# A change to a kernel

A Trainium2 kernel in raw Bass. Each change is traced through the code before it is run; then its result is given, and at the end why.

## The inputs

The reference program's inputs, by name, type and shape:

~~~text
L0_attn_query: float32 [16, 1024, 512]
L0_attn_key_param: float32 [1, 32, 512]
L0_attn_Wq: float32 [512, 512]
L0_attn_bq: float32 [512]
L0_attn_Wk: float32 [512, 512]
L0_attn_bk: float32 [512]
L0_attn_Wv: float32 [512, 512]
L0_attn_bv: float32 [512]
L0_attn_Wo: float32 [512, 512]
L0_attn_bo: float32 [512]
L0_ffn_Win: float32 [512, 64]
L0_ffn_bin_: float32 [64]
L0_ffn_W1: float32 [64, 16]
L0_ffn_b1: float32 [64, 16]
L0_ffn_W2: float32 [64, 16]
L0_ffn_b2: float32 [64]
L0_ffn_Wout: float32 [64, 512]
L0_ffn_bout: float32 [512]
~~~

## The kernel

This version passes the check below. Parts that the changes do not touch are left out, as marked.

~~~python
from contextlib import ExitStack
import concourse.bass as bass
from concourse import mybir
F32 = mybir.dt.float32
F32R = mybir.dt.float32r
BF16 = mybir.dt.bfloat16
I32 = mybir.dt.int32
ALU = mybir.AluOpType
ACT = mybir.ActivationFunctionType
AX = mybir.AxisListType
P = 128
GROUP = 4
UNROLL = 16
LOWEST = -3.0e38
EPS = 1e-5
LAG_X = 0
LAG_SCORE = 1
LAG_SIDE = 2
LAG_STEP = 3
LAG_COUNT = 4
LAG_CHECK = 8
LAG_PROB = 9
LAG_VALUE = 24
LAG_WO = 25
LAG_NORM1 = 26
LAG_Y = 27
LAG_YT = 28
LAG_S = 29
LAG_HINGE = 32
LAG_OUT = 36
LAG_NORM2 = 37
LAG_FINAL = 38
FILL = 3
def build_kernel(nc, query, key_param, Wq, bq, Wk, bk, Wv, bv, Wo, bo,
                 Win, bin_, W1, b1, W2, b2, Wout, bout, out):
    B, L, D = query.shape
    S = key_param.shape[1]
    M, INNER = W1.shape
    HD = Wq.shape[1]
    E = 32
    H = HD // E
    C = D // P
    TILES = B * L // P
    KH = M * INNER // P
    HPC = P // S
    SCALE = 1.0 / float(E) ** 0.5
    TOP = 8
    assert D == HD == H * S == 512 and E == S == 32 and M * 2 == P and TILES % UNROLL == 0
    HALF = L // H
# ... lines 50 to 53 left out
    with ExitStack() as ctx:
        def sb(name, shape, dt=F32):
            return ctx.enter_context(nc.sbuf_tensor(name, shape, dt))
        def sem(name):
            return ctx.enter_context(nc.semaphore(name))
        XR, RR, YR, OR, UR, HR = 2, 2, 16, 2, 8, 2
        x_sb = sb("x_sb", [P, XR, D])
        xr_sb = sb("xr_sb", [P, RR, D])
        xT_hi = sb("xT_hi", [P, C, P], F32R)
        xT_lo = sb("xT_lo", [P, C, P], F32R)
# ... lines 64 to 69 left out
        above = sb("above", [P, D])
        side = sb("side", [P, D], BF16)
# ... lines 72 to 84 left out
        oT_hi = sb("oT_hi", [P, C, P], F32R)
        oT_lo = sb("oT_lo", [P, C, P], F32R)
# ... lines 87 to 93 left out
        y_sb = sb("y_sb", [P, YR, D])
        yT = sb("yT", [P, C, P])
        s_sb = sb("s_sb", [P, 2, GROUP * P])
        hinge = sb("hinge", [P, HR, GROUP * P])
# ... lines 98 to 106 left out
        A_hi = sb("A_hi", [P, C, D], F32R)
        A_lo = sb("A_lo", [P, C, D], F32R)
        Wo_hi = sb("Wo_hi", [P, C, D], F32R)
        Wo_lo = sb("Wo_lo", [P, C, D], F32R)
        V_blk = sb("V_blk", [P, H, P])
        bias_rows = sb("bias_rows", [P, D], F32R)
        pick_c = sb("pick_c", [P, P], F32R)
        pick_bo = sb("pick_bo", [P, P], F32R)
        WinD = sb("WinD", [P, C, 2, M])
        WoutD = sb("WoutD", [P, D])
        bout_bc = sb("bout_bc", [P, D])
        bin2 = sb("bin2", [P, 1])
        w1c = sb("w1c", [P, KH])
        b1c = sb("b1c", [P, KH])
        w2c = sb("w2c", [P, KH])
        b2c = sb("b2c", [P, 1])
        ident = sb("ident", [P, P])
# ... lines 124 to 129 left out
        rest = cum[:].rearrange("p h k -> p (h k)").rearrange("p (a s) -> p a s", s=S)
        ranked = top8[:].rearrange("p h k -> p (h k)").rearrange("p (a s) -> p a s", s=S)
        ones_s = sb("ones_s", [P, S])
        tau_some = sb("tau_some", [P, HPC])
        Wk_sb, Wv_sb, Wq_sb, Wo_sb = (y_sb[:, n * C:(n + 1) * C, :] for n in range(4))
        A_f, WqT = (u_flat[:, n * C * D:(n + 1) * C * D].rearrange("p (c n) -> p c n", c=C) for n in range(2))
        kp_sb, c_full, bo_row, bv_row = (
            hinge[0:S, 0, :], hinge[0:1, 1, :], s_sb[0:1, 0, :], s_sb[0:1, 1, :])
        K_blk = acc[:, 0, :].rearrange("p (c n) -> p c n", c=C)
        bk_c = sb("bk_c", [P, C])
        bq_c = sb("bq_c", [P, C])
        ones_row = sb("ones_row", [1, P])
        kpT4, keysT4 = (r.rearrange("p (c n) -> p c n", c=C) for r in (acc[:, 1, :], o_sb[:, 0, :]))
        banks = [ctx.enter_context(nc.psum_tensor(f"bank{i}", [P, 512], F32)) for i in range(8)]
        xT_ps, z_ps, uT_ps, v_ps, o_ps, ys_ps, f_ps = (
            banks[0], [banks[1], banks[2]], banks[3], banks[4], banks[5], banks[6], banks[7])
        s_x = [sem(f"s_x{i}") for i in range(XR)]
        s_store = [sem(f"s_store{i}") for i in range(OR)]
        s_xT, s_xhi, s_xlo = sem("s_xT"), sem("s_xhi"), sem("s_xlo")
        s_score, s_top, s_cum, s_cand, s_tau = sem("s_score"), sem("s_top"), sem("s_cum"), sem("s_cand"), sem("s_tau")
        s_u1, s_above, s_side, s_sums, s_sumc, s_twice, s_inv, s_step = (
            sem("s_u1"), sem("s_above"), sem("s_side"), sem("s_sums"), sem("s_sumc"), sem("s_twice"),
            sem("s_inv"), sem("s_step"))
        s_count2 = sem("s_count2")
        s_differs, s_opens, s_openr, s_checked = (
            sem("s_differs"), sem("s_opens"), sem("s_openr"), sem("s_checked"))
        s_u, s_uT, s_p, s_v, s_ohi, s_olo, s_o = (
            sem("s_u"), sem("s_uT"), sem("s_p"), sem("s_v"), sem("s_ohi"), sem("s_olo"), sem("s_o"))
        s_xr = [sem(f"s_xr{i}") for i in range(RR)]
        s_r1, s_mean1, s_var1, s_ve1, s_rstd1, s_shift1 = (
            sem("s_r1"), sem("s_mean1"), sem("s_var1"), sem("s_ve1"), sem("s_rstd1"), sem("s_shift1"))
        s_y, s_yb, s_yT, s_yTc, s_s = sem("s_y"), sem("s_yb"), sem("s_yT"), sem("s_yTc"), sem("s_s")
        s_sc = sem("s_sc")
        s_hinge, s_acc = sem("s_hinge"), sem("s_acc")
        s_f, s_r2, s_mean2, s_var2 = sem("s_f"), sem("s_r2"), sem("s_mean2"), sem("s_var2")
        s_foldc, s_folds = sem("s_foldc"), sem("s_folds")
        s_ve2, s_rstd2, s_shift2, s_final = sem("s_ve2"), sem("s_rstd2"), sem("s_shift2"), sem("s_final")
        s_const, s_wload, s_smm, s_sev, s_ready = (
            sem("s_const"), sem("s_wload"), sem("s_smm"), sem("s_sev"), sem("s_ready"))
        s_zero, s_blk, s_c = sem("s_zero"), sem("s_blk"), sem("s_c")
        block = ctx.enter_context(nc.Block())
        SLOTS = TILES + FILL * UNROLL
        def slots(eng, slot, head=FILL, total=SLOTS):
            for turn in range(head):
                for j in range(UNROLL):
                    slot(turn, j)
            with eng.Fori(head, TILES // UNROLL) as turn:
                for j in range(UNROLL):
                    slot(turn, j)
            for turn in range(TILES // UNROLL, total // UNROLL):
                for j in range(UNROLL):
                    slot(turn, j)
        def in_range(turn, j, lag):
            return not isinstance(turn, int) or 0 <= turn * UNROLL + j - lag < TILES
        def so_far(turn, j, lag):
            n = turn * UNROLL + j - lag + 1
            return min(max(n, 0), TILES) if isinstance(n, int) else n
        def pair_place(turn, i):
            return (turn + i // UNROLL) % 2 * (H * C * P)
        def turns_of(turn, j, lag, ring):
            return turn * (UNROLL // ring) + (j - lag) // ring
        def batches(turn, j, half):
            lead = j - LAG_PROB
            if lead % GROUP < 2 and in_range(turn, j, LAG_PROB):
                yield lead - lead % GROUP, 2 * (lead % GROUP) + half
        def u_of(i):
            return u_sb[:, i // GROUP % 2, :, i % GROUP, :]
        def by_head(row):
            return row.rearrange("p (h s) -> p h s", h=H)
        def group_of(turn, i):
            return turn * (UNROLL // GROUP) + i // GROUP
        WLOADS = 23
        FILLS = 14 + S
        CONSTS = FILLS + 6
        @block.sync
        def _(sp):
            loads = [
                (kp_sb, key_param[0]),
                (Wk_sb, Wk.rearrange("(c p) n -> p c n", p=P)),
                (bk_c[:], bk.rearrange("(c p) -> p c", p=P)),
                (Wv_sb, Wv.rearrange("(c p) n -> p c n", p=P)),
                (bv_row, bv.rearrange("(a d) -> a d", a=1)),
                (Wq_sb, Wq.rearrange("(c p) n -> p c n", p=P)),
                (bq_c[:], bq.rearrange("(c p) -> p c", p=P)),
                (Wo_sb, Wo.rearrange("(c p) n -> p c n", p=P)),
                (bo_row, bo.rearrange("(a d) -> a d", a=1)),
                (WinD[:, :, 0, :], Win.rearrange("(c p) m -> p c m", p=P)),
                (WinD[:, :, 1, :], Win.rearrange("(c p) m -> p c m", p=P)),
                (bout_bc[:], bout.rearrange("(a d) -> a d", a=1).broadcast_to([P, D])),
                (b2c[0:M, :], b2.rearrange("(m a) -> m a", a=1)),
            ]
            for j in range(2):
                half = slice(j * M, (j + 1) * M)
                loads += [
                    (WoutD[half, :], Wout),
                    (bin2[half, :], bin_.rearrange("(m a) -> m a", a=1)),
                    (w1c[half, :], W1[:, j * KH:(j + 1) * KH]),
                    (b1c[half, :], b1[:, j * KH:(j + 1) * KH]),
                    (w2c[half, :], W2[:, j * KH:(j + 1) * KH]),
                ]
            sp.wait_ge(s_zero, 1)
            for dst, src in loads:
                sp.dma_start(dst, src, allow_slow_non_contiguous=True).then_inc(s_wload, 16)
            assert len(loads) == WLOADS
            LAG_STORE = LAG_FINAL + 2
            def slot(turn, j):
                base = turn * UNROLL
                if in_range(turn, j, 0):
                    tile = x_tiles[turn, j]
                    if not isinstance(turn, int) or base + j >= XR:
                        sp.wait_ge(s_xT, base + j - XR + 1)
                    sp.dma_start(x_sb[:, j % XR, :], tile).then_inc(s_x[j % XR], 16)
                if in_range(turn, j, LAG_NORM1):
                    i = j - LAG_NORM1
                    halves = [x_rows[turn + i // H, i % H, half] for half in range(2)]
                    if not isinstance(turn, int) or base + i >= RR:
                        sp.wait_ge(s_r1, base + i - RR + 1)
                    for half in range(2):
                        sp.dma_start(xr_sb[half * HALF:(half + 1) * HALF, i % RR, :], halves[half]).then_inc(s_xr[i % RR], 16)
                if in_range(turn, j, LAG_STORE):
                    i = j - LAG_STORE
                    halves = [out_rows[turn + i // H, i % H, half] for half in range(2)]
                    sp.wait_ge(s_final, base + i + 1)
                    for half in (1, 0):
                        sp.dma_start(halves[half], o_sb[half * HALF:(half + 1) * HALF, i % OR, :]).then_inc(
                                         s_store[i % OR], 16)
            slots(sp, slot)
            for r in range(OR):
                sp.wait_ge(s_store[r], 32 * (TILES // OR))
        @block.gpsimd
        def _(pool):
            nc.gpsimd.memset(b2c[:], 0.0).then_inc(s_zero, 1)
            nc.gpsimd.memset(ident[:], 0.0).then_inc(s_const, 1)
            nc.gpsimd.memset(go_on[:], 1.0).then_inc(s_const, 1)
            nc.gpsimd.memset(ones_s[:], 1.0).then_inc(s_const, 1)
            nc.gpsimd.memset(K_blk, 0.0).then_inc(s_const, 1)
            nc.gpsimd.memset(V_blk[:], 0.0).then_inc(s_const, 1)
            nc.gpsimd.memset(bias_rows[:].bitcast(F32), 0.0).then_inc(s_const, 1)
            nc.gpsimd.memset(pick_c[:].bitcast(F32), 0.0).then_inc(s_const, 1)
            nc.gpsimd.memset(pick_bo[:].bitcast(F32), 0.0).then_inc(s_const, 1)
            nc.gpsimd.memset(ones_row[:], 1.0).then_inc(s_const, 1)
            nc.gpsimd.memset(minus_half[:], -0.5).then_inc(s_const, 1)
            nc.gpsimd.memset(eps[:], EPS).then_inc(s_const, 1)
            nc.gpsimd.memset(per_row[:], -1.0 / D).then_inc(s_const, 1)
            nc.gpsimd.memset(per_row_sq[:], -1.0 / D ** 1.5).then_inc(s_const, 1)
            for k in range(S):
                nc.gpsimd.memset(rank_inv[:, k:k + 1], 1.0 / (k + 1)).then_inc(s_const, 1)
            nc.gpsimd.memset(ones_col[:], 1.0).then_inc(s_const, 1)
            pool.wait_ge(s_const, FILLS)
            nc.gpsimd.memset(go_on[:, :, 0:1], 0.0).then_inc(s_const, 1)
            for n, (pick, row) in enumerate(((pick_c, 0), (pick_c, E), (pick_bo, 2 * E), (pick_bo, 3 * E))):
                pool.wait_ge(s_const, FILLS + 1 + n)
                nc.gpsimd.memset(pick[row:row + 1, :].bitcast(F32), 1.0).then_inc(s_const, 1)
            pool.wait_ge(s_const, FILLS + 5)
            nc.gpsimd.affine_select(out=ident[:], in_=ident[:], compare_op=ALU.not_equal, fill=1.0,
                                    base=0, pattern=[[-1, P]], channel_multiplier=1).then_inc(s_const, 1)
            pool.wait_ge(s_wload, 16 * WLOADS)
            pool.wait_ge(s_const, CONSTS)
            def mean(t0, par, s_rows, total, s_mean, minus_mean, shift_sq, s_shift):
                if not isinstance(t0, int) or t0 >= 3:
                    pool.wait_ge(s_shift, t0 - 2)
                pool.wait_ge(s_rows, t0)
                nc.gpsimd.tensor_tensor(shift_sq[:, par:par + 1], total[:, par:par + 1], per_row_sq[:],
                                        ALU.mult).then_inc(s_mean, 1)
                nc.gpsimd.tensor_tensor(minus_mean[:, par:par + 1], total[:, par:par + 1], per_row[:],
                                        ALU.mult).then_inc(s_mean, 1)
            def norm(t0, par, s_var, var, s_ve, ve, s_mean, minus_mean, s_rstd, rstd, s_shift, shift, s_used):
                if not isinstance(t0, int) or t0 >= 2:
                    pool.wait_ge(s_rstd, t0 - 1)
                pool.wait_ge(s_var, t0)
                nc.gpsimd.tensor_tensor(ve[:], var[:, par:par + 1], eps[:], ALU.add).then_inc(s_ve, 1)
                if not isinstance(t0, int) or t0 >= 3:
                    pool.wait_ge(s_used, t0 - 2)
                    pool.wait_ge(s_shift, t0 - 2)
                pool.wait_ge(s_ve, t0)
                nc.gpsimd.tensor_tensor(rstd[:, par:par + 1], ve[:], minus_half[:], ALU.pow).then_inc(s_rstd, 1)
                pool.wait_ge(s_mean, 2 * t0)
                pool.wait_ge(s_rstd, t0)
                nc.gpsimd.tensor_tensor(shift[:, par:par + 1], minus_mean[:, par:par + 1], rstd[:, par:par + 1],
                                        ALU.mult).then_inc(s_shift, 1)
            def fold(s_in, t1, row, s_out):
                halves = by_head(row[:]).rearrange("p h (a s) -> p h a s", a=2)
                pool.wait_ge(s_in, t1)
                nc.gpsimd.tensor_tensor(halves[:, :, 0, :], halves[:, :, 0, :], halves[:, :, 1, :],
                                        ALU.add).then_inc(s_out, 1)
            def slot(turn, j):
                base = turn * UNROLL
# ... lines 317 to 321 left out
                    i = j - LAG_FINAL
                    norm(base + i + 1, i % 2, s_var2, var2, s_ve2, ve2, s_mean2, minus_mean2, s_rstd2, rstd2,
                         s_shift2, shift2, s_final)
                if in_range(turn, j, LAG_NORM1):
                    i = j - LAG_NORM1
                    mean(base + i + 1, i % 2, s_r1, sum1, s_mean1, minus_mean1, shift_sq1, s_shift1)
                if in_range(turn, j, LAG_SIDE):
                    i = j - LAG_SIDE
                    fold(s_side, base + i + 1, side, s_foldc)
                    fold(s_above, base + i + 1, above, s_folds)
                if in_range(turn, j, LAG_NORM2):
                    i = j - LAG_NORM2
                    mean(base + i + 1, i % 2, s_r2, sum2, s_mean2, minus_mean2, shift_sq2, s_shift2)
                if in_range(turn, j, LAG_YT):
                    i = j - LAG_YT
                    pool.wait_ge(s_yT, base + i + 1)
                    nc.gpsimd.tensor_tensor(y_sb[:, i % YR, :], y_sb[:, i % YR, :], bout_bc[:],
                                            ALU.add).then_inc(s_yb, 1)
            slots(pool, slot)
        STEPS = ([("kpT", c) for c in range(C)] + [("keysT", c) for c in range(C)] + [("V", 0)]
                 + [("WqT", c) for c in range(C)] + [("c", 0)] + [("A", c) for c in range(C)])
        def done(name):
            return max(i for i, (n, _) in enumerate(STEPS) if n == name) + 1
        @block.tensor
        def _(pe):
            pe.wait_ge(s_wload, 16 * WLOADS)
            pe.wait_ge(s_const, CONSTS)
            for n, (name, c) in enumerate(STEPS):
                ps = banks[n % 8]
                if n >= 8:
                    pe.wait_ge(s_sev, n - 7)
                here = slice(c * P, (c + 1) * P)
                if name == "kpT":
                    mm = nc.tensor.transpose(ps[:, 0:S], kp_sb[:, here], ident[0:S, 0:S])
                elif name == "keysT":
                    if c == 0:
                        pe.wait_ge(s_sev, done("kpT"))
                    for d in range(C):
                        mm = nc.tensor.matmul(ps[:, 0:P], Wk_sb[:, d, here], kpT4[:, d, :],
                                              start=(d == 0), stop=(d == C - 1))
                elif name == "V":
                    pe.wait_ge(s_sev, done("keysT"))
                    for d in range(C):
                        nc.tensor.matmul(ps[:], keysT4[:, d, :], Wv_sb[:, d, :], start=(d == 0), stop=False)
                    mm = nc.tensor.matmul(ps[:], ones_row[:], bv_row, start=False, stop=True)
                elif name == "WqT":
                    for d in range(C):
                        mm = nc.tensor.transpose(ps[:, d * P:(d + 1) * P], Wq_sb[:, d, here], ident[:])
                elif name == "c":
                    pe.wait_ge(s_blk, C)
                    for k in range(C):
                        mm = nc.tensor.matmul(ps[0:1, k * P:(k + 1) * P], bq_c[:, k:k + 1], K_blk[:, k, :],
                                              start=True, stop=True)
                else:
                    if c == 0:
                        pe.wait_ge(s_sev, done("WqT"))
                    for k in range(C):
                        mm = nc.tensor.matmul(ps[:, k * P:(k + 1) * P], WqT[:, k, here], K_blk[:, k, :],
                                              start=True, stop=True)
                mm.then_inc(s_smm, 1)
            pe.wait_ge(s_ready, 4)
            pe.wait_ge(s_c, 4)
            pe.wait_ge(s_sev, len(STEPS))
            def three_pass(ps, hi, lo, w_hi, w_lo):
                for c in range(C):
                    nc.tensor.matmul(ps[:], hi[:, c, :], w_hi[:, c, :], start=False, stop=False)
                    nc.tensor.matmul(ps[:], hi[:, c, :], w_lo[:, c, :], start=False, stop=False)
                    mm = nc.tensor.matmul(ps[:], lo[:, c, :], w_hi[:, c, :], start=False, stop=(c == C - 1))
                return mm
            def probabilities(turn, j, half):
                for lead, b in batches(turn, j, half):
                    base = turn * UNROLL
                    if b == 0:
                        pe.wait_ge(s_checked, group_of(turn, lead) + 1)
                    if not isinstance(turn, int) or base + lead + b >= 1:
                        pe.wait_ge(s_p, base + lead + b)
                    for a in range(HPC):
                        mm = nc.tensor.transpose(
                            uT_ps[:, a * P:(a + 1) * P],
                            u_sb[:, lead // GROUP % 2, HPC * b + a].rearrange("p g s -> p (g s)"), ident[:])
                    mm.then_inc(s_uT, 1)
            def slot(turn, j):
                base = turn * UNROLL
                if in_range(turn, j, LAG_SCORE):
                    i = j - LAG_SCORE
                    pe.wait_ge(s_xhi, base + i + 1)
                    pe.wait_ge(s_xlo, base + i + 1)
                    if not isinstance(turn, int) or base + i >= 2:
                        pe.wait_ge(s_u1, base + i - 1)
                    z = z_ps[i % 2]
                    nc.tensor.matmul(z[:], pick_c[:], bias_rows[:], start=True, stop=False)
                    three_pass(z, xT_hi, xT_lo, A_hi, A_lo).then_inc(s_score, 1)
                lead = j - LAG_CHECK
                if lead % GROUP == 0 and in_range(turn, j, LAG_CHECK):
                    pe.wait_ge(s_differs, group_of(turn, lead) + 1)
                    if not isinstance(turn, int) or base + lead > 0:
                        pe.wait_ge(s_p, base + lead)
                    nc.tensor.matmul(uT_ps[0:1, 0:GROUP], ones_col[:], differs[:], start=True,
                                     stop=True).then_inc(s_opens, 1)
                if in_range(turn, j, LAG_X):
                    i = j - LAG_X
                    pe.wait_ge(s_x[i % XR], 16 * (turns_of(turn, j, LAG_X, XR) + 1))
                    if not isinstance(turn, int) or base + i >= 1:
                        pe.wait_ge(s_xhi, base + i)
                        pe.wait_ge(s_xlo, base + i)
                    for c in range(C):
                        mm = nc.tensor.transpose(xT_ps[:, c * P:(c + 1) * P], x_sb[:, i % XR, c * P:(c + 1) * P],
                                                 ident[:])
                    mm.then_inc(s_xT, 1)
                if in_range(turn, j, LAG_YT):
                    i = j - LAG_YT
                    pe.wait_ge(s_y, base + i + 1)
                    if not isinstance(turn, int) or base + i >= 1:
                        pe.wait_ge(s_sc, base + i)
                    for c in range(C):
                        mm = nc.tensor.transpose(ys_ps[:, c * P:(c + 1) * P], y_sb[:, i % YR, c * P:(c + 1) * P],
                                                 ident[:])
                    mm.then_inc(s_yT, 1)
                probabilities(turn, j, 0)
                if in_range(turn, j, LAG_WO):
                    i = j - LAG_WO
                    pe.wait_ge(s_ohi, base + i + 1)
                    pe.wait_ge(s_olo, base + i + 1)
                    if not isinstance(turn, int) or base + i >= 1:
                        pe.wait_ge(s_r1, base + i)
                    nc.tensor.matmul(o_ps[:], pick_bo[:], bias_rows[:], start=True, stop=False)
                    three_pass(o_ps, oT_hi, oT_lo, Wo_hi, Wo_lo).then_inc(s_o, 1)
                if in_range(turn, j, LAG_VALUE):
                    i = j - LAG_VALUE
                    if i % UNROLL == 0:
                        pe.wait_ge(s_p, base + i + UNROLL)
                    if not isinstance(turn, int) or base + i >= 1:
                        pe.wait_ge(s_olo, base + i)
                    nc.tensor.matmul(v_ps[:], V_blk[:, i % H, :],
                                     pT[:, bass.ds(pair_place(turn, i) + i % H * C * P, C * P)],
                                     start=True, stop=True).then_inc(s_v, 1)
                if in_range(turn, j, LAG_YT):
                    i = j - LAG_YT
                    pe.wait_ge(s_yTc, base + i + 1)
                    for c in range(C):
                        mm = nc.tensor.matmul(ys_ps[:, 0:P], WinD[:, c, :, :].rearrange("p a m -> p (a m)"),
                                              yT[:, c, :], start=(c == 0), stop=(c == C - 1))
                    mm.then_inc(s_s, 1)
                probabilities(turn, j, 1)
                if in_range(turn, j, LAG_OUT):
                    i = j - LAG_OUT
                    if i % GROUP == 0:
                        pe.wait_ge(s_acc, (group_of(turn, i) + 1) * KH)
                    if not isinstance(turn, int) or base + i >= 1:
                        pe.wait_ge(s_r2, base + i)
                    q = i % GROUP
                    nc.tensor.matmul(f_ps[:], acc[:, (i // GROUP) % 2, q * P:(q + 1) * P], WoutD[:],
                                     start=True, stop=True).then_inc(s_f, 1)
            slots(pe, slot)
        @block.scalar
        def _(act):
            for n, (name, c) in enumerate(STEPS):
                ps = banks[n % 8]
                act.wait_ge(s_smm, n + 1)
                if name == "kpT":
                    for a in range(HPC):
                        cp = nc.scalar.copy(kpT4[:, c, a * S:(a + 1) * S], ps[:, 0:S])
                    cp.then_inc(s_sev, 1)
                elif name == "keysT":
                    nc.scalar.activation(keysT4[:, c, :], ps[:, 0:P], ACT.Identity,
                                         bias=bk_c[:, c:c + 1]).then_inc(s_sev, 1)
                elif name == "V":
                    act.wait_ge(s_const, CONSTS)
                    for a in range(HPC):
                        rows = slice(a * S, (a + 1) * S)
# ... lines 492 to 499 left out
            def probabilities(turn, j, half):
                for lead, b in batches(turn, j, half):
                    base = turn * UNROLL
                    jc, h0 = (lead // GROUP) % C, HPC * b
                    act.wait_ge(s_uT, base + lead + b + 1)
                    if not isinstance(turn, int) or base + lead >= 2 * UNROLL:
                        act.wait_ge(s_v, base + (lead - lead % UNROLL) - 2 * UNROLL + h0 + HPC)
                    place = pT[:, bass.ds(pair_place(turn, lead) + h0 * C * P, HPC * C * P)]
                    nc.scalar.activation(place.rearrange("p (a c n) -> p a c n", a=HPC, c=C)[:, :, jc, :],
                                         uT_ps[:].rearrange("p (a n) -> p a n", a=HPC),
                                         ACT.Relu).then_inc(s_p, 1)
            def square(turn, j, lag, s_mean, s_before, n_before, shift_sq, s_ve, var, s_var):
                i = j - lag
                t0 = turn * UNROLL + i + 1
                act.wait_ge(s_mean, 2 * t0)
                if not isinstance(t0, int) or t0 >= 3:
                    act.wait_ge(s_ve, t0 - 2)
                if not isinstance(n_before, int) or n_before > 0:
                    act.wait_ge(s_before, n_before)
                nc.scalar.activation(unread[:], y_sb[:, i % YR, :], ACT.Square,
                                     bias=shift_sq[:, i % 2:i % 2 + 1], scale=1.0 / D ** 0.5,
                                     accum_out=var[:, i % 2:i % 2 + 1]).then_inc(s_var, 1)
            def make_hinge(turn, j, half):
                i = j - LAG_HINGE
                lead = i - i % GROUP
                if not in_range(turn, 0, -lead):
                    return
                base, g, k = turn * UNROLL, group_of(turn, lead), 2 * (i % GROUP) + half
                if k == 0:
                    act.wait_ge(s_sc, base + lead + GROUP)
                if not isinstance(turn, int) or base + lead > 0 or k >= HR:
                    act.wait_ge(s_acc, g * KH + k - HR + 1)
                nc.scalar.activation(hinge[:, k % HR, :], s_sb[:, (lead // GROUP) % 2, :], ACT.Relu,
                                     bias=b1c[:, k:k + 1], scale=w1c[:, k:k + 1]).then_inc(s_hinge, 1)
            def slot(turn, j):
                base = turn * UNROLL
                if in_range(turn, j, LAG_WO):
                    i = j - LAG_WO
                    act.wait_ge(s_v, base + i + 1)
                    if not isinstance(turn, int) or base + i >= 1:
                        act.wait_ge(s_o, base + i)
                    nc.scalar.copy(oT_hi[:].rearrange("p c n -> p (c n)"), v_ps[:]).then_inc(s_ohi, 1)
                if in_range(turn, j, LAG_S):
                    i = j - LAG_S
                    par, q = (i // GROUP) % 2, i % GROUP
                    act.wait_ge(s_s, base + i + 1)
                    if not isinstance(turn, int) or base + i >= 2 * GROUP:
                        act.wait_ge(s_hinge, (group_of(turn, i) - 1) * KH)
                    nc.scalar.activation(s_sb[:, par, q * P:(q + 1) * P], ys_ps[:, 0:P], ACT.Identity,
                                         bias=bin2[:]).then_inc(s_sc, 1)
                if in_range(turn, j, LAG_FINAL):
                    i = j - LAG_FINAL
                    act.wait_ge(s_shift2, base + i + 1)
                    if not isinstance(turn, int) or base + i >= OR:
                        act.wait_ge(s_store[i % OR], 32 * turns_of(turn, j, LAG_FINAL, OR))
                    nc.scalar.activation(o_sb[:, i % OR, :], y_sb[:, i % YR, :], ACT.Identity,
                                         bias=shift2[:, i % 2:i % 2 + 1], scale=rstd2[:, i % 2:i % 2 + 1]
                                         ).then_inc(s_final, 1)
                if in_range(turn, j, LAG_Y):
                    i = j - LAG_Y
                    act.wait_ge(s_shift1, base + i + 1)
                    nc.scalar.activation(y_sb[:, i % YR, :], y_sb[:, i % YR, :], ACT.Identity,
                                         bias=shift1[:, i % 2:i % 2 + 1], scale=rstd1[:, i % 2:i % 2 + 1]
                                         ).then_inc(s_y, 1)
                if in_range(turn, j, LAG_COUNT):
                    i = j - LAG_COUNT
                    act.wait_ge(s_u, base + i + 1)
                    if (not isinstance(turn, int) or base + i >= UR) and i % GROUP == 0:
                        act.wait_ge(s_differs, group_of(turn, i) - 1)
                    if not isinstance(turn, int) or base + i >= 1:
                        act.wait_ge(s_count2, base + i)
                    for s_var, lag in ((s_var1, LAG_NORM1), (s_var2, LAG_NORM2)):
                        squares = so_far(turn, j - 1, lag)
# ... lines 573 to 589 left out
                if in_range(turn, j, LAG_SIDE):
# ... lines 591 to 595 left out
                    if (not isinstance(turn, int) or base + i >= UR) and i % GROUP == 0:
                        act.wait_ge(s_differs, group_of(turn, i) - 1)
                    nc.scalar.activation(side[:], u_raw[:, i % 2, :], ACT.Sign,
                                         accum_out=count1[:, i % UR:i % UR + 1]).then_inc(s_side, 1)
                    nc.scalar.activation(above[:], u_raw[:, i % 2, :], ACT.Relu).then_inc(s_above, 1)
                if in_range(turn, j, LAG_NORM1):
                    square(turn, j, LAG_NORM1, s_mean1, s_count2, so_far(turn, j, LAG_COUNT), shift_sq1, s_ve1,
# ... lines 603 to 611 left out
        def _(dve):
            dve.wait_ge(s_const, CONSTS)
            dve.wait_ge(s_sev, done("keysT"))
            for c in range(C):
                for a in range(HPC):
                    rows = slice(a * S, (a + 1) * S)
                    cp = nc.vector.tensor_copy(K_blk[rows, c, rows], keysT4[rows, c, 0:S])
                cp.then_inc(s_blk, 1)
            for n, (full, row, ready) in enumerate(((bo_row, 2 * E, 0), (c_full, 0, done("c")))):
                if ready:
                    dve.wait_ge(s_sev, ready)
                nc.vector.tensor_copy(bias_rows[row:row + 1, :], full).then_inc(s_c, 1)
                dve.wait_ge(s_c, 2 * n + 1)
                nc.vector.tensor_tensor(bias_rows[row + E:row + E + 1, :], full,
                                        bias_rows[row:row + 1, :].bitcast(F32), ALU.subtract).then_inc(s_c, 1)
            for n, (full, hi, lo, ready) in enumerate(((Wo_sb, Wo_hi, Wo_lo, 0), (A_f, A_hi, A_lo, done("A")))):
                if ready:
                    dve.wait_ge(s_sev, ready)
                nc.vector.tensor_copy(hi[:], full).then_inc(s_ready, 1)
                dve.wait_ge(s_ready, 2 * n + 1)
                nc.vector.tensor_tensor(lo[:], full, hi[:].bitcast(F32), ALU.subtract).then_inc(s_ready, 1)
            def spread(row):
                return row.unsqueeze(2).broadcast_to([P, H, S])
            def sort_tile(par, q):
                with dve.Fori(0, H // HPC) as quarter:
                    block = u_flat[:, bass.ds(quarter * (HPC * GROUP * S) + par * (H * GROUP * S), HPC * GROUP * S)]
# ... lines 638 to 659 left out
            def residual(t1, ps, s_prod, other, s_other, n_other, rows, total, s_mean, s_rows):
                dve.wait_ge(s_prod, t1)
                dve.wait_ge(s_other, n_other)
                if not isinstance(t1, int) or t1 >= 3:
                    dve.wait_ge(s_mean, 2 * t1 - 4)
                nc.vector.scalar_tensor_tensor(rows, ps[:], 0.0, other, ALU.add, ALU.add,
                                               accum_out=total).then_inc(s_rows, 1)
            def lower_half(row):
                return by_head(row[:])[:, :, 0:S // 2]
            def slot(turn, j):
# ... lines 670 to 687 left out
                if in_range(turn, j, LAG_STEP):
                    t1 = base + (j - LAG_STEP) + 1
                    dve.wait_ge(s_foldc, t1)
                    nc.vector.tensor_reduce(sum_side[:], lower_half(side), AX.X, ALU.add).then_inc(s_sumc, 1)
                    dve.wait_ge(s_folds, t1)
                    nc.vector.tensor_reduce(sum_above[:], lower_half(above), AX.X, ALU.add).then_inc(s_sums, 1)
                    dve.wait_ge(s_sumc, t1)
                    nc.vector.tensor_scalar(twice[:], sum_side[:], float(S), 2.0, ALU.add, ALU.max).then_inc(s_twice, 1)
                if in_range(turn, j, LAG_NORM1):
                    i = j - LAG_NORM1
                    if not isinstance(turn, int) or base + i >= YR:
                        dve.wait_ge(s_final, base + i - YR + 1)
                    residual(base + i + 1, o_ps, s_o, xr_sb[:, i % RR, :], s_xr[i % RR],
                             32 * (turns_of(turn, j, LAG_NORM1, RR) + 1), y_sb[:, i % YR, :],
                             sum1[:, i % 2:i % 2 + 1], s_mean1, s_r1)
                if in_range(turn, j, LAG_STEP):
                    t1 = base + (j - LAG_STEP) + 1
                    dve.wait_ge(s_twice, t1)
                    nc.vector.reciprocal(twice_inv[:], twice[:]).then_inc(s_inv, 1)
                if in_range(turn, j, LAG_NORM2):
# ... lines 708 to 716 left out
                if in_range(turn, j, LAG_STEP):
# ... lines 718 to 721 left out
                    nc.vector.scalar_tensor_tensor(u_of(i), spread(step[:]), -2.0, by_head(u_raw[:, i % 2, :]),
                                                   ALU.mult, ALU.add).then_inc(s_u, 1)
                if in_range(turn, j, LAG_SCORE) and not isinstance(turn, int):
                    dve.wait_ge(s_score, base + (j - LAG_SCORE) + 1)
# ... lines 726 to 791 left out
_INS = ['query', 'key_param', 'Wq', 'bq', 'Wk', 'bk', 'Wv', 'bv', 'Wo', 'bo']
_FFN = ['Win', 'bin_', 'W1', 'b1', 'W2', 'b2', 'Wout', 'bout']
_NAMES = ['L0_attn_' + n for n in _INS] + ['L0_ffn_' + n for n in _FFN]
_OUTS = [((16, 1024, 512), 'float32')]
def kernel(**inputs):
# ... lines 797 to 802 left out
    for name in _NAMES:
        a = _np.ascontiguousarray(inputs[name])
        arrays[f"in_{name}_dram"] = a
        args.append(nc.dram_tensor(f"in_{name}_dram", a.shape, _mybir.dt.from_np(a.dtype), kind="ExternalInput").ap())
    for i, (shape, dtype) in enumerate(_OUTS):
        dt = _mybir.dt.from_np(_np.dtype(dtype))
        args.append(nc.dram_tensor(f"out_{i}_dram", shape, dt, kind="ExternalOutput").ap())
# ... lines 810 to 814 left out
~~~

## The check

Each version is built for the chip and then run in the instruction-level simulator with its race detector on. The run must end, and the outputs must be finite and agree with the reference within bounds. A version can fail by a data race, a semaphore race, a deadlock, NaN or inf, wrong values, a read of memory that it has not written, or a refusal by the build. The simulator fills memory that was never written with NaN and refuses most reads of bytes that still belong to an earlier tile.

## Change 1, to the kernel above

~~~diff
--- before.py
+++ after.py
@@ -20,16 +20,18 @@
 LAG_COUNT = 4
 LAG_CHECK = 8
 LAG_PROB = 9
+LAG_XB = 25
 LAG_VALUE = 24
 LAG_WO = 25
 LAG_NORM1 = 26
 LAG_Y = 27
 LAG_YT = 28
 LAG_S = 29
-LAG_HINGE = 32
-LAG_OUT = 36
-LAG_NORM2 = 37
-LAG_FINAL = 38
+LAG_SC = 30
+LAG_HINGE = 33
+LAG_OUT = 37
+LAG_NORM2 = 38
+LAG_FINAL = 39
 FILL = 3
 def build_kernel(nc, query, key_param, Wq, bq, Wk, bk, Wv, bv, Wo, bo,
                  Win, bin_, W1, b1, W2, b2, Wout, bout, out):
@@ -111,8 +113,9 @@
         V_blk = sb("V_blk", [P, H, P])
         bias_rows = sb("bias_rows", [P, D], F32R)
         pick_c = sb("pick_c", [P, P], F32R)
-        pick_bo = sb("pick_bo", [P, P], F32R)
-        WinD = sb("WinD", [P, C, 2, M])
+        bo_bc = sb("bo_bc", [P, D])
+        Win_sb = sb("Win_sb", [P, C, M])
+        s_rows = sb("s_rows", [P, 2, M])
         WoutD = sb("WoutD", [P, D])
         bout_bc = sb("bout_bc", [P, D])
         bin2 = sb("bin2", [P, 1])
@@ -133,12 +136,12 @@
         tau_some = sb("tau_some", [P, HPC])
         Wk_sb, Wv_sb, Wq_sb, Wo_sb = (y_sb[:, n * C:(n + 1) * C, :] for n in range(4))
         A_f, WqT = (u_flat[:, n * C * D:(n + 1) * C * D].rearrange("p (c n) -> p c n", c=C) for n in range(2))
-        kp_sb, c_full, bo_row, bv_row = (
-            hinge[0:S, 0, :], hinge[0:1, 1, :], s_sb[0:1, 0, :], s_sb[0:1, 1, :])
+        kp_sb, c_full, bv_row = (
+            hinge[0:S, 0, :], hinge[0:1, 1, :], s_sb[0:1, 1, :])
         K_blk = acc[:, 0, :].rearrange("p (c n) -> p c n", c=C)
         bk_c = sb("bk_c", [P, C])
         bq_c = sb("bq_c", [P, C])
-        ones_row = sb("ones_row", [1, P])
+        ones_row = above[0:1, 0:P]
         kpT4, keysT4 = (r.rearrange("p (c n) -> p c n", c=C) for r in (acc[:, 1, :], o_sb[:, 0, :]))
         banks = [ctx.enter_context(nc.psum_tensor(f"bank{i}", [P, 512], F32)) for i in range(8)]
         xT_ps, z_ps, uT_ps, v_ps, o_ps, ys_ps, f_ps = (
@@ -158,8 +161,9 @@
         s_xr = [sem(f"s_xr{i}") for i in range(RR)]
         s_r1, s_mean1, s_var1, s_ve1, s_rstd1, s_shift1 = (
             sem("s_r1"), sem("s_mean1"), sem("s_var1"), sem("s_ve1"), sem("s_rstd1"), sem("s_shift1"))
+        s_xb = sem("s_xb")
         s_y, s_yb, s_yT, s_yTc, s_s = sem("s_y"), sem("s_yb"), sem("s_yT"), sem("s_yTc"), sem("s_s")
-        s_sc = sem("s_sc")
+        s_srow, s_sT, s_sc = sem("s_srow"), sem("s_sT"), sem("s_sc")
         s_hinge, s_acc = sem("s_hinge"), sem("s_acc")
         s_f, s_r2, s_mean2, s_var2 = sem("s_f"), sem("s_r2"), sem("s_mean2"), sem("s_var2")
         s_foldc, s_folds = sem("s_foldc"), sem("s_folds")
@@ -198,9 +202,9 @@
             return row.rearrange("p (h s) -> p h s", h=H)
         def group_of(turn, i):
             return turn * (UNROLL // GROUP) + i // GROUP
-        WLOADS = 23
-        FILLS = 14 + S
-        CONSTS = FILLS + 6
+        WLOADS = 22
+        FILLS = 13 + S
+        CONSTS = FILLS + 4
         @block.sync
         def _(sp):
             loads = [
@@ -212,9 +216,8 @@
                 (Wq_sb, Wq.rearrange("(c p) n -> p c n", p=P)),
                 (bq_c[:], bq.rearrange("(c p) -> p c", p=P)),
                 (Wo_sb, Wo.rearrange("(c p) n -> p c n", p=P)),
-                (bo_row, bo.rearrange("(a d) -> a d", a=1)),
-                (WinD[:, :, 0, :], Win.rearrange("(c p) m -> p c m", p=P)),
-                (WinD[:, :, 1, :], Win.rearrange("(c p) m -> p c m", p=P)),
+                (bo_bc[:], bo.rearrange("(a d) -> a d", a=1).broadcast_to([P, D])),
+                (Win_sb[:], Win.rearrange("(c p) m -> p c m", p=P)),
                 (bout_bc[:], bout.rearrange("(a d) -> a d", a=1).broadcast_to([P, D])),
                 (b2c[0:M, :], b2.rearrange("(m a) -> m a", a=1)),
             ]
@@ -266,8 +269,7 @@
             nc.gpsimd.memset(V_blk[:], 0.0).then_inc(s_const, 1)
             nc.gpsimd.memset(bias_rows[:].bitcast(F32), 0.0).then_inc(s_const, 1)
             nc.gpsimd.memset(pick_c[:].bitcast(F32), 0.0).then_inc(s_const, 1)
-            nc.gpsimd.memset(pick_bo[:].bitcast(F32), 0.0).then_inc(s_const, 1)
-            nc.gpsimd.memset(ones_row[:], 1.0).then_inc(s_const, 1)
+            nc.gpsimd.memset(ones_row, 1.0).then_inc(s_const, 1)
             nc.gpsimd.memset(minus_half[:], -0.5).then_inc(s_const, 1)
             nc.gpsimd.memset(eps[:], EPS).then_inc(s_const, 1)
             nc.gpsimd.memset(per_row[:], -1.0 / D).then_inc(s_const, 1)
@@ -277,10 +279,10 @@
             nc.gpsimd.memset(ones_col[:], 1.0).then_inc(s_const, 1)
             pool.wait_ge(s_const, FILLS)
             nc.gpsimd.memset(go_on[:, :, 0:1], 0.0).then_inc(s_const, 1)
-            for n, (pick, row) in enumerate(((pick_c, 0), (pick_c, E), (pick_bo, 2 * E), (pick_bo, 3 * E))):
+            for n, row in enumerate((0, E)):
                 pool.wait_ge(s_const, FILLS + 1 + n)
-                nc.gpsimd.memset(pick[row:row + 1, :].bitcast(F32), 1.0).then_inc(s_const, 1)
-            pool.wait_ge(s_const, FILLS + 5)
+                nc.gpsimd.memset(pick_c[row:row + 1, :].bitcast(F32), 1.0).then_inc(s_const, 1)
+            pool.wait_ge(s_const, FILLS + 3)
             nc.gpsimd.affine_select(out=ident[:], in_=ident[:], compare_op=ALU.not_equal, fill=1.0,
                                     base=0, pattern=[[-1, P]], channel_multiplier=1).then_inc(s_const, 1)
             pool.wait_ge(s_wload, 16 * WLOADS)
@@ -325,18 +327,23 @@
                 if in_range(turn, j, LAG_NORM1):
                     i = j - LAG_NORM1
                     mean(base + i + 1, i % 2, s_r1, sum1, s_mean1, minus_mean1, shift_sq1, s_shift1)
-                if in_range(turn, j, LAG_SIDE):
-                    i = j - LAG_SIDE
-                    fold(s_side, base + i + 1, side, s_foldc)
-                    fold(s_above, base + i + 1, above, s_folds)
                 if in_range(turn, j, LAG_NORM2):
                     i = j - LAG_NORM2
                     mean(base + i + 1, i % 2, s_r2, sum2, s_mean2, minus_mean2, shift_sq2, s_shift2)
+                if in_range(turn, j, LAG_XB):
+                    i = j - LAG_XB
+                    pool.wait_ge(s_xr[i % RR], 32 * (turns_of(turn, j, LAG_XB, RR) + 1))
+                    nc.gpsimd.tensor_tensor(xr_sb[:, i % RR, :], xr_sb[:, i % RR, :], bo_bc[:],
+                                            ALU.add).then_inc(s_xb, 1)
                 if in_range(turn, j, LAG_YT):
                     i = j - LAG_YT
                     pool.wait_ge(s_yT, base + i + 1)
                     nc.gpsimd.tensor_tensor(y_sb[:, i % YR, :], y_sb[:, i % YR, :], bout_bc[:],
                                             ALU.add).then_inc(s_yb, 1)
+                if in_range(turn, j, LAG_SIDE):
+                    i = j - LAG_SIDE
+                    fold(s_side, base + i + 1, side, s_foldc)
+                    fold(s_above, base + i + 1, above, s_folds)
             slots(pool, slot)
         STEPS = ([("kpT", c) for c in range(C)] + [("keysT", c) for c in range(C)] + [("V", 0)]
                  + [("WqT", c) for c in range(C)] + [("c", 0)] + [("A", c) for c in range(C)])
@@ -363,7 +370,7 @@
                     pe.wait_ge(s_sev, done("keysT"))
                     for d in range(C):
                         nc.tensor.matmul(ps[:], keysT4[:, d, :], Wv_sb[:, d, :], start=(d == 0), stop=False)
-                    mm = nc.tensor.matmul(ps[:], ones_row[:], bv_row, start=False, stop=True)
+                    mm = nc.tensor.matmul(ps[:], ones_row, bv_row, start=False, stop=True)
                 elif name == "WqT":
                     for d in range(C):
                         mm = nc.tensor.transpose(ps[:, d * P:(d + 1) * P], Wq_sb[:, d, here], ident[:])
@@ -380,11 +387,11 @@
                                               start=True, stop=True)
                 mm.then_inc(s_smm, 1)
             pe.wait_ge(s_ready, 4)
-            pe.wait_ge(s_c, 4)
+            pe.wait_ge(s_c, 2)
             pe.wait_ge(s_sev, len(STEPS))
-            def three_pass(ps, hi, lo, w_hi, w_lo):
+            def three_pass(ps, hi, lo, w_hi, w_lo, start):
                 for c in range(C):
-                    nc.tensor.matmul(ps[:], hi[:, c, :], w_hi[:, c, :], start=False, stop=False)
+                    nc.tensor.matmul(ps[:], hi[:, c, :], w_hi[:, c, :], start=start and c == 0, stop=False)
                     nc.tensor.matmul(ps[:], hi[:, c, :], w_lo[:, c, :], start=False, stop=False)
                     mm = nc.tensor.matmul(ps[:], lo[:, c, :], w_hi[:, c, :], start=False, stop=(c == C - 1))
                 return mm
@@ -410,7 +417,7 @@
                         pe.wait_ge(s_u1, base + i - 1)
                     z = z_ps[i % 2]
                     nc.tensor.matmul(z[:], pick_c[:], bias_rows[:], start=True, stop=False)
-                    three_pass(z, xT_hi, xT_lo, A_hi, A_lo).then_inc(s_score, 1)
+                    three_pass(z, xT_hi, xT_lo, A_hi, A_lo, start=False).then_inc(s_score, 1)
                 lead = j - LAG_CHECK
                 if lead % GROUP == 0 and in_range(turn, j, LAG_CHECK):
                     pe.wait_ge(s_differs, group_of(turn, lead) + 1)
@@ -432,7 +439,9 @@
                     i = j - LAG_YT
                     pe.wait_ge(s_y, base + i + 1)
                     if not isinstance(turn, int) or base + i >= 1:
-                        pe.wait_ge(s_sc, base + i)
+                        pe.wait_ge(s_srow, base + i)
+                    if not isinstance(turn, int) or base + i >= 2:
+                        pe.wait_ge(s_sc, base + i - 1)
                     for c in range(C):
                         mm = nc.tensor.transpose(ys_ps[:, c * P:(c + 1) * P], y_sb[:, i % YR, c * P:(c + 1) * P],
                                                  ident[:])
@@ -444,8 +453,7 @@
                     pe.wait_ge(s_olo, base + i + 1)
                     if not isinstance(turn, int) or base + i >= 1:
                         pe.wait_ge(s_r1, base + i)
-                    nc.tensor.matmul(o_ps[:], pick_bo[:], bias_rows[:], start=True, stop=False)
-                    three_pass(o_ps, oT_hi, oT_lo, Wo_hi, Wo_lo).then_inc(s_o, 1)
+                    three_pass(o_ps, oT_hi, oT_lo, Wo_hi, Wo_lo, start=True).then_inc(s_o, 1)
                 if in_range(turn, j, LAG_VALUE):
                     i = j - LAG_VALUE
                     if i % UNROLL == 0:
@@ -459,9 +467,17 @@
                     i = j - LAG_YT
                     pe.wait_ge(s_yTc, base + i + 1)
                     for c in range(C):
-                        mm = nc.tensor.matmul(ys_ps[:, 0:P], WinD[:, c, :, :].rearrange("p a m -> p (a m)"),
-                                              yT[:, c, :], start=(c == 0), stop=(c == C - 1))
+                        mm = nc.tensor.matmul(ys_ps[:, 0:M], yT[:, c, :], Win_sb[:, c, :], start=(c == 0),
+                                              stop=(c == C - 1))
                     mm.then_inc(s_s, 1)
+                if in_range(turn, j, LAG_S):
+                    i = j - LAG_S
+                    pe.wait_ge(s_srow, base + i + 1)
+                    pe.wait_ge(s_yTc, so_far(turn, j, LAG_YT))
+                    if not isinstance(turn, int) or base + i >= 1:
+                        pe.wait_ge(s_sc, base + i)
+                    nc.tensor.transpose(ys_ps[:, P:2 * P], s_rows[:].rearrange("p a m -> p (a m)"),
+                                        ident[:]).then_inc(s_sT, 1)
                 probabilities(turn, j, 1)
                 if in_range(turn, j, LAG_OUT):
                     i = j - LAG_OUT
@@ -541,11 +557,17 @@
                     nc.scalar.copy(oT_hi[:].rearrange("p c n -> p (c n)"), v_ps[:]).then_inc(s_ohi, 1)
                 if in_range(turn, j, LAG_S):
                     i = j - LAG_S
+                    act.wait_ge(s_s, base + i + 1)
+                    if not isinstance(turn, int) or base + i >= 1:
+                        act.wait_ge(s_sT, base + i)
+                    nc.scalar.copy(s_rows[:], ys_ps[:, 0:M].unsqueeze(1).broadcast_to([P, 2, M])).then_inc(s_srow, 1)
+                if in_range(turn, j, LAG_SC):
+                    i = j - LAG_SC
                     par, q = (i // GROUP) % 2, i % GROUP
-                    act.wait_ge(s_s, base + i + 1)
+                    act.wait_ge(s_sT, base + i + 1)
                     if not isinstance(turn, int) or base + i >= 2 * GROUP:
                         act.wait_ge(s_hinge, (group_of(turn, i) - 1) * KH)
-                    nc.scalar.activation(s_sb[:, par, q * P:(q + 1) * P], ys_ps[:, 0:P], ACT.Identity,
+                    nc.scalar.activation(s_sb[:, par, q * P:(q + 1) * P], ys_ps[:, P:2 * P], ACT.Identity,
                                          bias=bin2[:]).then_inc(s_sc, 1)
                 if in_range(turn, j, LAG_FINAL):
                     i = j - LAG_FINAL
@@ -617,13 +639,11 @@
                     rows = slice(a * S, (a + 1) * S)
                     cp = nc.vector.tensor_copy(K_blk[rows, c, rows], keysT4[rows, c, 0:S])
                 cp.then_inc(s_blk, 1)
-            for n, (full, row, ready) in enumerate(((bo_row, 2 * E, 0), (c_full, 0, done("c")))):
-                if ready:
-                    dve.wait_ge(s_sev, ready)
-                nc.vector.tensor_copy(bias_rows[row:row + 1, :], full).then_inc(s_c, 1)
-                dve.wait_ge(s_c, 2 * n + 1)
-                nc.vector.tensor_tensor(bias_rows[row + E:row + E + 1, :], full,
-                                        bias_rows[row:row + 1, :].bitcast(F32), ALU.subtract).then_inc(s_c, 1)
+            dve.wait_ge(s_sev, done("c"))
+            nc.vector.tensor_copy(bias_rows[0:1, :], c_full).then_inc(s_c, 1)
+            dve.wait_ge(s_c, 1)
+            nc.vector.tensor_tensor(bias_rows[E:E + 1, :], c_full, bias_rows[0:1, :].bitcast(F32),
+                                    ALU.subtract).then_inc(s_c, 1)
             for n, (full, hi, lo, ready) in enumerate(((Wo_sb, Wo_hi, Wo_lo, 0), (A_f, A_hi, A_lo, done("A")))):
                 if ready:
                     dve.wait_ge(s_sev, ready)
@@ -697,8 +717,7 @@
                     i = j - LAG_NORM1
                     if not isinstance(turn, int) or base + i >= YR:
                         dve.wait_ge(s_final, base + i - YR + 1)
-                    residual(base + i + 1, o_ps, s_o, xr_sb[:, i % RR, :], s_xr[i % RR],
-                             32 * (turns_of(turn, j, LAG_NORM1, RR) + 1), y_sb[:, i % YR, :],
+                    residual(base + i + 1, o_ps, s_o, xr_sb[:, i % RR, :], s_xb, base + i + 1, y_sb[:, i % YR, :],
                              sum1[:, i % 2:i % 2 + 1], s_mean1, s_r1)
                 if in_range(turn, j, LAG_STEP):
                     t1 = base + (j - LAG_STEP) + 1
~~~

### Trace

1. Hunks in order.
   - Lags: adds LAG_XB 25 and LAG_SC 30; HINGE, OUT, NORM2 and FINAL each go up by one.
   - Buffers: `pick_bo`, `WinD` and `bo_row` go; `bo_bc`, `Win_sb`, `s_rows` come; `ones_row` becomes `above[0:1, 0:P]`.
   - Semaphores: `s_xb`, `s_srow`, `s_sT` are added.
   - Counts: WLOADS 22, FILLS 13+S, CONSTS FILLS+4.
   - SP loads `bo_bc` and `Win_sb`. Pool drops fills and picks, gains the XB add on `xr_sb`, and moves the folds to the slot's end.
   - PE: `ones_row` operand, `s_c` wait 2, `three_pass` start flag, YT waits, a swapped Win matmul, a new transpose into `ys_ps[:, P:2P]`.
   - ACT: copy into `s_rows`, then SC at lag 30.
   - DVE: only `c_full` is split; the residual waits on `s_xb`.

2. Setup counts. Loads are kp, Wk, bk, Wv, bv, Wq, bq, Wo, bo, Win, bout, b2 = 12, plus 2×5 = 22, matching WLOADS. Fills are ident, go_on, ones_s, K_blk, V_blk, bias_rows, pick_c, ones_row, minus_half, eps, per_row, per_row_sq = 12, plus S, plus ones_col = 13+S. Then go_on gives FILLS+1, the picks give +2 and +3 behind waits of +1 and +2, and affine_select waits +3 and gives +4 = CONSTS. All agree.

3. Does `ones_row` inside `above` survive until its read? Pool's memset precedes PE through `s_const`. PE reads it in "V", and ACT waits on `s_smm` for every step before its slots write `above`. Pool folds `above` only after `s_above`. Ordered.

4. Bias rows. DVE waits `s_sev` for done("c") = 14, copies row 0, waits `s_c` 1, and writes row 32; PE waits 2. Step "c" needs `s_blk`, which DVE has already raised, so the earlier blocking wait makes no cycle. Rows 64 and 96 stay zero and `pick_c` selects only 0 and 32. The two SBUF inputs of the subtract both start at partition 0.

5. `three_pass(o_ps, ..., start=True)`: the first matmul has start for c=0 only, and the remaining eleven accumulate. The Trainium skill's PSUM page says a group's first matmul must clear the bits, and this one does. For z the pick matmul still starts and `start=False` follows. bo now enters through `xr_sb`, broadcast over all rows, the same sum as before.

6. XB buffer hazards. For tile i, Pool waits `s_xr[i%2]` for 32*(i//2+1): tile 0 gives 32, tile 3 gives 64, tile 127 gives 32*64 = 2048; two DMAs of 16 per tile match. DVE reads after `s_xb >= i+1`. SP overwrites for tile i+2 after `s_r1 >= i+1`, which follows that read and hence Pool's write. `bo_bc` is covered by Pool's full `s_wload` wait. All operands are SBUF, legal for Pool.

7. Does Pool block for ever, since XB has lag 25 while SP loads at lag 26? Pool slot k needs SP slot k+1. There the x load waits `s_xT >= k`, tile k-1, PE slot k-1; the xr load of tile k-25 waits `s_r1 >= k-26`, tile k-27, DVE slot k-1, whose `s_xb` comes from Pool slot k-2 and whose fold from Pool slot k-2. SP's store in slot k needs tile k-41 final. First trip: Pool slot 25 needs SP slot 26, which needs `s_xT` 25 from PE slot 24, no Pool XB involved. Every edge points backward, so this closes.

8. Folds moved last. The fold of tile k-2 in Pool slot k now stands behind mean2 (DVE slot k), XB (step 7) and YT (PE slot k). Its printed consumer is DVE STEP of tile k-2, slot k+1. DVE slot k uses the fold of tile k-3, Pool slot k-1. PE slot k's YT needs `s_y` from ACT slot k-1 and `s_srow`/`s_sc` from the start of ACT slot k. No printed wait in slot k needs slot k's fold.

9. New s path, arithmetic. yT chunk c as stationary and Win_sb chunk c as moving give rows × 64 in `ys_ps[:, 0:64]`. ACT copies it twice into `[P, 2, 64]`; the transpose gives partition (a,m), free row, as the old WinD product did. `bin2` is then added per partition. The transpose's shapes are 128×128, and the path is fp32 throughout. The parameters named `s_rows` in `mean` and `residual` only shadow the buffer locally.

10. Do PE and ACT or the yT reader meet in bank 6? PE slot k: YT tile k-28 waits `s_srow >= k-28` (copy of k-29 done) and `s_sc >= k-29` (SC of k-30 done). Its matmul waits `s_yTc`. The S transpose of k-29 follows. ACT's copy of tile k-28 is in slot k+1 and waits `s_s >= k-27` and `s_sT >= k-28`, so the S transpose of k-29 has completed. SC of k-29 waits `s_sT >= k-28`. PE's next YT waits for both reads. Bank accesses alternate fully.

11. Ends of that chain. Tile 0: ACT copies in slot 29 with no `s_sT` wait, and PE's slot 29 YT waits `s_srow >= 1` before touching the bank. Last tile 127: PE slot 156 waits `s_srow >= 128`, `s_yTc >= 128` (capped by so_far), `s_sc >= 127`; all are reachable. The single `s_rows` buffer is rewritten only after `s_sT >= i`, the previous transpose's read.

12. Can PE and ACT block each other here? PE slot k waits ACT's early slot k; those ACT lines wait `s_v`, `s_o`, `s_s` and `s_sT` from PE slot k-1. ACT slot k-1 needs Pool slot k-1 norms, fed by ACT slot k-2, and means, fed by DVE slot k-1, in turn fed by PE up to the early part of slot k-1. No cycle.

13. Shifted lags. SC of tile lead+3 is in slot lead+33, where hinge k=0 waits for it; before it was lead+32 with hinge 32. SC of group g+2 starts at lead+38, hinges of g end at lead+36. OUT stays 4 after HINGE, NORM2 1 after OUT. Tile i+16 re-enters `y_sb` at i+42, after FINAL at i+39. Store lag 41 ends in slot 168, below 176. At loop entry base is 48, above 41. hinge_step is left out; only its LAG constant moves.

14. Space: freed 512+2048+512, added 2048+1024+512, net +512 bytes per partition. The full total cannot be formed. Three more semaphores are minor.

15. Forecast: no fault is found. The riskiest new access is the transpose into `ys_ps[:, P:2P]` beside ACT's read of `ys_ps[:, 0:M]`; `act.wait_ge(s_sT, base + i)` with `pe.wait_ge(s_srow, base + i)` closes it. The XB wait ahead of the load's lag closes by SP's older dependencies. The remainder of the risk lies in left-out slot lines.

Verdict before the run: it passes the check (chance of passing: 88 in 100).

### Result

The version passed the check.

## Why change 1 passed

A near version failed with a data race:

~~~text
PsumBankConflict: PSUM bank conflict (core 0): PE WRITE(bank6) and the earlier Activation READ(bank6) both use PSUM bank 6, partitions 0-31, and nothing orders them: the earlier instruction is Activation instruction #1921 and engine PE is only synchronized with Activation instructions through #1920.
Prior Instruction I-11118 : ACT Activation wait:S[s_hinge]>=240 out=[dt.float32@s_sb_set+768:[[1024, 128], [1, 128]]] in=[dt.float32@bank6_set+128:[[512, 128], [1, 128]], dt.float32@bin2_set:[[1, 128], [1, 1]], 1, 0] func=ActivationFunctionType.Identity  update:S[s_sc]++1
[cut]
~~~

From that version to this one:

~~~diff
--- before.py
+++ after.py
@@ -328,8 +328,4 @@
                     i = j - LAG_NORM1
                     mean(base + i + 1, i % 2, s_r1, sum1, s_mean1, minus_mean1, shift_sq1, s_shift1)
-                if in_range(turn, j, LAG_SIDE):
-                    i = j - LAG_SIDE
-                    fold(s_side, base + i + 1, side, s_foldc)
-                    fold(s_above, base + i + 1, above, s_folds)
                 if in_range(turn, j, LAG_NORM2):
                     i = j - LAG_NORM2
@@ -345,4 +341,8 @@
                     nc.gpsimd.tensor_tensor(y_sb[:, i % YR, :], y_sb[:, i % YR, :], bout_bc[:],
                                             ALU.add).then_inc(s_yb, 1)
+                if in_range(turn, j, LAG_SIDE):
+                    i = j - LAG_SIDE
+                    fold(s_side, base + i + 1, side, s_foldc)
+                    fold(s_above, base + i + 1, above, s_folds)
             slots(pool, slot)
         STEPS = ([("kpT", c) for c in range(C)] + [("keysT", c) for c in range(C)] + [("V", 0)]
@@ -474,6 +474,7 @@
                     i = j - LAG_S
                     pe.wait_ge(s_srow, base + i + 1)
-                    n_y = so_far(turn, j, LAG_YT)
-                    pe.wait_ge(s_yTc, n_y)
+                    pe.wait_ge(s_yTc, so_far(turn, j, LAG_YT))
+                    if not isinstance(turn, int) or base + i >= 1:
+                        pe.wait_ge(s_sc, base + i)
                     nc.tensor.transpose(ys_ps[:, P:2 * P], s_rows[:].rearrange("p a m -> p (a m)"),
                                         ident[:]).then_inc(s_sT, 1)
~~~

The tight place is bank 6 at the last tile. PE's transpose of tile i writes `ys_ps[:, P:2 * P]`, and ACT's `LAG_SC` activation of tile i-1 reads the same columns in the same slot. ACT copies into `s_rows` before that read, so `pe.wait_ge(s_srow, base + i + 1)` does not cover it.

In slots that still have a YT block, its `pe.wait_ge(s_sc, base + i - 1)`, with its tile one higher, demands the same count earlier on PE. Slot 156 has no YT block: tile 127 had its YT in slot 155. Only `pe.wait_ge(s_sc, base + i)` in the `LAG_S` block, value 127, then orders the write after tile 126's read.

The near version lacks that line. In its message `s_hinge>=240` is 30*8, hence group 31, and `s_sb_set+768` is par 1, q 2, hence tile 126. The only bank 6 write left to PE is the transpose of tile 127, so it is the likely partner, though the message prints only "PE WRITE(bank6)". The moved folds touch neither side. The rule is in the message: two engines used one PSUM bank and "nothing orders them". The Trainium skill's PSUM page says such an overlap collides even at different columns.

On a chip. No chip run of this version is shown, and a pass in the simulator leaves that open.

The trace in hindsight. The forecast was right. Steps 10 and 11 carry it. Step 10 recounts correctly for slots with a YT block. Step 11 gives the deciding value, `s_sc >= 127` in slot 156, but tests it only for being reachable, not for tile 126's read that it guards.

Step 15 is false: it says `act.wait_ge(s_sT, base + i)` with `pe.wait_ge(s_srow, base + i)` "closes it". The second line is in the YT block, absent in slot 156; the copy of tile 127 is covered by `pe.wait_ge(s_srow, base + i + 1)`, value 128. The closer race was with the `LAG_SC` read.

Steps 8, 12 and 13 lean partly on left-out slot lines. The pass settles, for the simulator, the doubts about Pool's order and the shifted lags.

To carry over. When a change adds a second write and read of one PSUM bank in a software pipeline, check each pair again in the drain slots, where the block whose waits covered it has stopped running. Count whether the writer's own waits still reach the last read.
